# A change to a kernel

A Trainium2 kernel in Tile. Each change is traced through the code before it is run; then its result is given, and at the end why.

## The inputs

The reference program's inputs, by name, type and shape:

~~~text
x: float32 [128, 32, 128]
itok_B_0_8: int32 [128]
itok_B_0_2: int32 [128]
L0_cond_W1: float32 [10, 128, 32]
L0_cond_b1: float32 [10, 32]
L0_cond_W2: float32 [10, 32, 128]
L0_cond_b2: float32 [10, 128]
L0_cond_gamma: float32 [10, 128]
L0_cond_beta: float32 [10, 128]
L0_ffn_w_gate: float32 [512, 128]
L0_ffn_w_up: float32 [512, 128]
L0_ffn_w_down: float32 [128, 512]
L1_cond_wi: float32 [5, 128, 512]
L1_cond_wo: float32 [5, 512, 128]
L1_cond_swi: float32 [2, 128, 512]
L1_cond_swo: float32 [2, 512, 128]
L1_cond_g1: float32 [384, 128]
L1_cond_g2: float32 [128, 3]
L1_ffn_ln1_g: float32 [128]
L1_ffn_ln1_b: float32 [128]
L1_ffn_w_qkv: float32 [128, 384]
L1_ffn_b_qkv: float32 [384]
L1_ffn_w_o: float32 [128, 128]
L1_ffn_b_o: float32 [128]
L1_ffn_ln2_g: float32 [128]
L1_ffn_ln2_b: float32 [128]
L1_ffn_gate_w: float32 [128, 8]
L1_ffn_gate_b: float32 [8]
L1_ffn_W1: float32 [8, 128, 512]
L1_ffn_b1: float32 [8, 512]
L1_ffn_W2: float32 [8, 512, 128]
L1_ffn_b2: float32 [8, 128]
~~~

## The kernel

This version passes the check below.

~~~python
from contextlib import ExitStack, nullcontext
import concourse.bass as bass
import concourse.tile as tile
from concourse import mybir
from concourse._compat import with_exitstack
F32 = mybir.dt.float32
BF16 = mybir.dt.bfloat16
I32 = mybir.dt.int32
U32 = mybir.dt.uint32
F32R = mybir.dt.float32r
AF = mybir.ActivationFunctionType
ALU = mybir.AluOpType
AX = mybir.AxisListType
P = 128
D = 128
F = 512
NB = 128
NTOK = 4096
NT = 35
GS = 4
NE = 8
CAPR = 4096 + 640
NBLK = 71
EVERY = 16
LABELS = None
ET = mybir.EngineType
MAN = [ET.Pool]
XR = 130
BIGI = 1000000
MAGIC = 12582912.0
EPS = 1e-5
C_ID = 0
C_TRI = 128
C_M32 = 256
C_BLK = 384
C_MB = 512
C_MH = 516
C_PM = 520
C_PD = 521
C_PI = 522
C_M16 = 524
C_I8 = 528
C_I35 = 536
C_T4 = 571
C_LANG = 608
C_I140 = 704
C_BO = 844
C_NM = 972
C_EB = 1100
C_I71 = 1108
C_N = 1180
def _const():
    import numpy as np
    c = np.zeros((P, C_N), np.float32)
    p = np.arange(P)
    c[:, C_ID : C_ID + P] = np.eye(P)
    c[:, C_TRI : C_TRI + P] = p[:, None] < p[None, :]
    c[:, C_M32 : C_M32 + P] = p[None, :] // 32
    c[:16, C_BLK : C_BLK + P] = (np.arange(16) % 4)[:, None] == (p // 32)[None, :]
    c[:, C_MB : C_MB + 4] = (p // 32)[:, None] == np.arange(4)[None, :]
    c[:, C_MH : C_MH + 4] = ((p // 8) % 4)[:, None] == np.arange(4)[None, :]
    c[:, C_PM] = p % 32
    c[:, C_PD] = p // 32
    c[:, C_PI] = p
    c[:16, C_M16 : C_M16 + 4] = (np.arange(16) // 4)[:, None] == np.arange(4)[None, :]
    c[:, C_I8 : C_I8 + 8] = np.arange(8)
    c[:, C_I35 : C_I35 + 35] = np.arange(35)
    c[:, C_T4 : C_T4 + 35] = 4 * np.arange(35)
    c[:, C_LANG : C_LANG + 96] = -1.0
    for s in (0, 32, 64):
        c[:, C_LANG + s : C_LANG + s + 10] = np.arange(10)
    c[:, C_I140 : C_I140 + 140] = np.arange(140)
    for s in (10, 42, 74):
        c[s, C_BO : C_BO + P] = 1.0
    c[:4, C_NM : C_NM + P] = np.where((p // 32)[None, :] == np.arange(4)[:, None], 0.0, -1e30)
    c[:, C_EB : C_EB + 8] = np.arange(8) * CAPR
    c[:, C_I71 : C_I71 + 71] = np.arange(71)
    return c
@with_exitstack
def kernel_body(
    ctx: ExitStack,
    tc: tile.TileContext,
    x: bass.AP,
    lang: bass.AP,
    typ: bass.AP,
    l0tab: bass.AP,
    biasr: bass.AP,
    wffn: bass.AP,
    wiwo: bass.AP,
    sw: bass.AP,
    g1p: bass.AP,
    wqkv: bass.AP,
    wo4: bass.AP,
    moew: bass.AP,
    misc: bass.AP,
    cst: bass.AP,
    out: bass.AP,
    dbg=None,
):
    nc = tc.nc
    pe, dve, act, pool, sp = nc.tensor, nc.vector, nc.scalar, nc.gpsimd, nc.sync
    ISQ = 1.0 / (8.0 ** 0.5)
    cp = ctx.enter_context(tc.tile_pool(name="cp", bufs=1))
    sm = ctx.enter_context(tc.tile_pool(name="sm", bufs=2))
    ph1 = ctx.enter_context(ExitStack())
    p1 = ph1.enter_context(tc.tile_pool(name="p1", bufs=1))
    p2 = ph1.enter_context(tc.tile_pool(name="p2", bufs=2))
    ps = ph1.enter_context(tc.tile_pool(name="ps", bufs=1, space=bass.MemoryType.PSUM))
    dp = ctx.enter_context(tc.tile_pool(name="dp", bufs=1, space=bass.MemoryType.DRAM))
    xs = dp.tile([NE * CAPR + P, XR], F32, name="xs")
    x2o = dp.tile([NTOK, D], F32, name="x2o")
    ybuf = dp.tile([2 * NTOK, D], F32, name="ybuf")
    uid = [0]
    PB = {"b": 3, "c": 2, "d": 2, "o": 1}
    def PS(tag="b", dt=F32):
        uid[0] += 1
        return ps.tile([P, 512 if dt == F32 else 1024], dt, tag=tag, name=f"ps{uid[0]}", bufs=PB[tag])
    def sb(pl, shape, dt=F32, tag=None, **kw):
        uid[0] += 1
        return pl.tile(shape, dt, tag=tag, name=f"{tag}_{uid[0]}", **kw)
    def mm(o, l, r, s=True, e=True):
        return pe.matmul(o, l, r, start=s, stop=e)
    def after(ins, prev):
        for q in prev:
            tc.add_manual_dep(
                ins.ins,
                q.ins.name,
                mybir.DependencyInfo(mybir.DependencyClass.Sync, mybir.DependencyReason.DATA),
                reason="scattered rows",
            )
    def disjoint(ins, prev):
        for q in prev:
            tc.declare_no_dep(ins.ins, q.ins, reason="disjoint rows")
    def behind(lst, k):
        return tc.issue_after(lst[-k].ins) if len(lst) >= k else nullcontext()
    wld = []
    c = cp.tile([P, C_N], F32, name="cst_sb")
    lab = cp.tile([P, 2], I32, name="lab")
    sp.dma_start(lab[:, 0:1], lang)
    sp.dma_start(lab[:, 1:2], typ)
    sp.dma_start(c, cst)
    wf = p1.tile([P, 3 * F], F32, name="wf", tag="pr")
    sp.dma_start(wf, wffn)
    bt = p1.tile([96, 384], F32, name="bt", tag="bt")
    pool.memset(bt, 0.0)
    for s in (0, 32, 64):
        sp.dma_start(bt[s : s + 11, :], biasr)
    mi = cp.tile([P, 26], F32, name="mi")
    sp.dma_start(mi, misc)
    wsi = p1.tile([P, 2 * F], F32, name="wsi", tag="hs")
    sp.dma_start(wsi, sw[:, 0 : 2 * F])
    wso = cp.tile([P, 2 * F], F32, name="wso")
    sp.dma_start(wso, sw[:, 2 * F : 4 * F])
    swh = cp.tile([P, 2 * F], F32R, name="swh")
    swl = cp.tile([P, 2 * F], F32R, name="swl")
    wg1 = cp.tile([P, 3 * D], F32, name="wg1")
    sp.dma_start(wg1, g1p)
    wq = cp.tile([P, 3 * D], F32, name="wq")
    sp.dma_start(wq, wqkv)
    wo = cp.tile([P, 4 * D], F32, name="wo")
    sp.dma_start(wo, wo4)
    BQ, BK, BV, G1, B1, G2, B2 = range(7)
    GW, GB, W2G = 7, 15, 23
    ident = c[:, C_ID : C_ID + P]
    identb = cp.tile([P, P], BF16, name="identb")
    dve.tensor_copy(identb, ident)
    trib = cp.tile([P, P], BF16, name="trib")
    dve.tensor_copy(trib, c[:, C_TRI : C_TRI + P])
    ones = cp.tile([P, P], F32, name="ones")
    pool.memset(ones, 1.0)
    onesb = cp.tile([P, P], BF16, name="onesb")
    pool.memset(onesb, 1.0)
    bob = cp.tile([96, P], BF16, name="bob")
    dve.tensor_copy(bob, c[0:96, C_BO : C_BO + P])
    nmb = cp.tile([4, P], BF16, name="nmb")
    dve.tensor_copy(nmb, c[0:4, C_NM : C_NM + P])
    blkb = cp.tile([4, P], BF16, name="blkb")
    dve.tensor_copy(blkb, c[0:4, C_BLK : C_BLK + P])
    mhalf = cp.tile([P, GS], F32, name="mhalf")
    pool.memset(mhalf, -0.5)
    ebase = cp.tile([P, GS], F32, name="ebase")
    pool.memset(ebase, 2.718281828459045)
    labf = cp.tile([P, 2], F32, name="labf")
    dve.tensor_copy(labf, lab)
    oht = cp.tile([P, 5], F32, name="oht")
    dve.tensor_scalar(oht, c[:, C_I8 : C_I8 + 5], labf[:, 1:2], None, ALU.is_equal)
    psa = PS()
    mm(psa[:, 0:5], c[:, C_TRI : C_TRI + P], oht)
    mm(psa[:, 8:13], ones, oht)
    pc = cp.tile([P, 5], F32, name="pc")
    dve.tensor_scalar(pc, psa[:, 8:13], 0.25, 0.375, ALU.mult, ALU.add)
    dve.tensor_scalar(pc, pc, MAGIC, None, ALU.add)
    dve.tensor_scalar(pc, pc, MAGIC, 4.0, ALU.subtract, ALU.mult)
    st5 = cp.tile([P, 6], F32, name="st5")
    dve.memset(st5[:, 0:1], 0.0)
    for e in range(5):
        dve.tensor_add(st5[:, e + 1 : e + 2], st5[:, e : e + 1], pc[:, e : e + 1])
    rk = cp.tile([P, 5], F32, name="rk")
    dve.tensor_add(rk, psa[:, 0:5], st5[:, 0:5])
    dve.tensor_mul(rk, rk, oht)
    pos = cp.tile([P, 4], F32, name="pos")
    dve.tensor_reduce(pos[:, 0:1], rk, AX.X, ALU.add)
    dve.tensor_scalar(pos[:, 1:2], pos[:, 0:1], 0.25, -0.375, ALU.mult, ALU.add)
    dve.tensor_scalar(pos[:, 1:2], pos[:, 1:2], MAGIC, None, ALU.add)
    dve.tensor_scalar(pos[:, 1:2], pos[:, 1:2], MAGIC, None, ALU.subtract)
    dve.scalar_tensor_tensor(pos[:, 2:3], pos[:, 1:2], -4.0, pos[:, 0:1], ALU.mult, ALU.add)
    selq = cp.tile([P, P], F32, name="selq")
    dve.tensor_scalar(selq, c[:, C_M32 : C_M32 + P], pos[:, 2:3], None, ALU.is_equal)
    et = cp.tile([P, 3, NT], F32, name="et")
    dve.tensor_scalar(et[:, 2, :], c[:, C_I35 : C_I35 + NT], pos[:, 1:2], None, ALU.is_equal)
    dve.tensor_scalar(et[:, 0, :], et[:, 2, :], c[:, C_PI : C_PI + 1], None, ALU.mult)
    dve.tensor_scalar(et[:, 1, :], et[:, 2, :], labf[:, 0:1], None, ALU.mult)
    psb = PS()
    mm(psb[:, 0 : 3 * NT], selq, et.rearrange("p a t -> p (a t)"))
    xif = cp.tile([P, NT], F32, name="xif")
    dve.tensor_scalar(xif, psb[:, 0:NT], 32.0, c[:, C_PM : C_PM + 1], ALU.mult, ALU.add)
    xidx = cp.tile([P, NT], I32, name="xidx")
    dve.tensor_copy(xidx, xif)
    widx = cp.tile([P, NT], I32, name="widx")
    dve.tensor_scalar(widx, psb[:, NT : 2 * NT], 32.0, c[:, C_PM : C_PM + 1], ALU.mult, ALU.add)
    valid = cp.tile([P, NT], F32, name="valid")
    dve.tensor_copy(valid, psb[:, 2 * NT : 3 * NT])
    inv = cp.tile([P, NT], F32, name="inv")
    dve.tensor_scalar(inv, valid, -float(BIGI), float(BIGI), ALU.mult, ALU.add)
    oidx = cp.tile([P, NT], I32, name="oidx")
    dve.tensor_add(oidx, xif, inv)
    te = cp.tile([P, NT], F32, name="te")
    dve.tensor_scalar(te, c[:, C_T4 : C_T4 + NT], st5[:, 1:2], None, ALU.is_ge)
    for e in range(2, 5):
        dve.scalar_tensor_tensor(te, c[:, C_T4 : C_T4 + NT], st5[:, e : e + 1], te, ALU.is_ge, ALU.add)
    tei = cp.tile([P, NT], I32, name="tei")
    dve.tensor_copy(tei, te)
    ohl = cp.tile([P, 96], F32, name="ohl")
    dve.tensor_scalar(ohl, c[:, C_LANG : C_LANG + 96], labf[:, 0:1], None, ALU.is_equal)
    pm = cp.tile([P, 4 * NT], F32, name="pm")
    dve.tensor_scalar(pm, c[:, C_I140 : C_I140 + 4 * NT], pos[:, 0:1], None, ALU.is_equal)
    psc = PS()
    mm(psc[0:96, 0 : 4 * NT], ohl, pm)
    ohs = cp.tile([96, 4 * NT], BF16, name="ohs")
    dve.tensor_copy(ohs, psc[0:96, 0 : 4 * NT])
    b3 = cp.tile([96, 384], BF16, name="b3")
    dve.tensor_copy(b3[0:32, :], bt[0:32, :])
    bh = p1.tile([96, 384], BF16, name="bh", tag="bh")
    for s in (32, 64):
        q = slice(s, s + 32)
        dve.tensor_copy(bh[q, :], bt[q, :])
        dve.tensor_sub(bt[q, :], bt[q, :], bh[q, :])
    dve.tensor_copy(b3[32:64, :], bt[32:64, :])
    dve.tensor_copy(bh[64:96, :], bt[64:96, :])
    dve.tensor_sub(b3[64:96, :], bt[64:96, :], bh[64:96, :])
    wt = cp.tile([P, 3 * F], BF16, name="wt")
    wm = cp.tile([P, 16], F32, name="wm")
    dve.tensor_reduce(wm[:, 0:3], wf.rearrange("p (a f) -> p a f", a=3), AX.X, ALU.add, apply_absolute_value=True)
    psd = PS()
    mm(psd[:, 0:3], ones, wm[:, 0:3])
    dve.tensor_scalar(wm[:, 3:6], psd[:, 0:3], 1.0 / (D * F), 1e-5, ALU.mult, ALU.max)
    dve.reciprocal(wm[:, 6:9], wm[:, 3:6])
    dve.tensor_scalar(wm[:, 9:12], wm[:, 3:6], 1.0 / 127.0, None, ALU.mult)
    for i in range(3):
        q = slice(i * F, (i + 1) * F)
        dve.tensor_scalar(wf[:, q], wf[:, q], wm[:, 6 + i : 7 + i], MAGIC, ALU.mult, ALU.add)
    dve.tensor_scalar(wf, wf, MAGIC, 1.0, ALU.subtract, ALU.min)
    dve.tensor_scalar(wt, wf, -1.0, None, ALU.max)
    act.copy(swh, wsi)
    dve.tensor_sub(swl, wsi, swh.bitcast(F32))
    bqm = cp.tile([P, 8], F32, name="bqm")
    dve.tensor_scalar(bqm[:, 0:4], c[:, C_MB : C_MB + 4], mi[:, BQ : BQ + 1], None, ALU.mult)
    dve.tensor_scalar(bqm[:, 4:8], c[:, C_MH : C_MH + 4], mi[:, BK : BK + 1], None, ALU.mult)
    def lnstats(src, n, tag):
        stt = sb(sm, [P, GS, 6], tag=tag + "s")
        mv = sb(sm, [P, GS, 2], tag=tag + "m")
        for j in range(n):
            dve.bn_stats(stt[:, j, :], src[:, j, :])
            dve.bn_aggr(mv[:, j, :], stt[:, j, :])
        r = sb(sm, [P, GS], tag=tag + "r")
        pool.tensor_scalar(r[:, 0:n], mv[:, 0:n, 1], EPS, 1.0, ALU.add, ALU.mult)
        pool.tensor_tensor(r[:, 0:n], r[:, 0:n], mhalf[:, 0:n], ALU.pow)
        return mv, r
    run = cp.tile([P, 1, 8], F32, name="run0")
    dve.tensor_copy(run[:, 0, :], c[:, C_EB : C_EB + 8])
    run = run[:, 0, :]
    xs_sc = []
    x2_sc = []
    fills = []
    zf = cp.tile([P, 4, XR], F32, name="zf")
    pool.memset(zf, 0.0)
    pool.memset(zf[:, :, XR - 1].bitcast(I32), BIGI)
    dmy = sp.dma_start(xs[NE * CAPR : NE * CAPR + P, :], zf[:, 0, :])
    NG = (NT + GS - 1) // GS
    st = {"run": run}
    def group(g):
        t0 = g * GS
        n = min(GS, NT - t0)
        N = n * P
        T = [slice(j * P, (j + 1) * P) for j in range(n)]
        xg = sb(p2, [P, GS, D], tag="xg")
        wg = sb(p2, [P, GS, 257], tag="wg")
        for j in range(n):
            t = t0 + j
            pool.indirect_dma_start(
                out=xg[:, j, :], out_offset=None, in_=x[:, :],
                in_offset=bass.IndirectOffsetOnAxis(ap=xidx[:, t : t + 1], axis=0),
            )
            if g and j % 2:
                yield
        for j in range(n):
            t = t0 + j
            pool.indirect_dma_start(
                out=wg[:, j, :], out_offset=None, in_=l0tab[:, :],
                in_offset=bass.IndirectOffsetOnAxis(ap=widx[:, t : t + 1], axis=0),
            )
            if g and j % 2:
                yield
        ohx = sb(p2, [96, F], BF16, tag="ohx")
        pool.tensor_scalar(
            ohx[:, 0:N].rearrange("p (s k) -> p s k", k=32),
            ohs[:, 4 * t0 : 4 * (t0 + n)].unsqueeze(2).to_broadcast([96, 4 * n, 32]),
            1.0, 0.0, ALU.mult, ALU.add,
        )
        yield
        yield
        pX = PS("b")
        for j in range(n):
            pe.transpose(pX[:, T[j]], xg[:, j, :], ident)
        xT = sb(p1, [P, F], tag="xT")
        act.copy(xT[:, 0:N], pX[:, 0:N])
        pW = PS("b")
        for j in range(n):
            pe.transpose(pW[:, T[j]], wg[:, j, 0:D], ident)
        w1T = sb(p1, [P, F], tag="w1T")
        act.copy(w1T[:, 0:N], pW[:, 0:N])
        yield
        pH = PS("b")
        for j in range(n):
            mm(pH[:, T[j]], w1T[:, T[j]], xT[:, T[j]], True, False)
            mm(pH[:, T[j]], nmb, blkb, False, True)
        hT = sb(p1, [P, F], tag="hT")
        for j in range(n):
            act.activation(hT[:, T[j]], pH[:, T[j]], AF.Relu, bias=wg[:, j, 256:257])
        yield
        pY = PS("b")
        for j in range(n):
            mm(pY[:, T[j]], hT[:, T[j]], wg[:, j, D : 2 * D], True, False)
            mm(pY[:, T[j]], ohx[:, T[j]], b3[:, 0:D], False, True)
        y = sb(p1, [P, GS, D], tag="y")
        dve.tensor_add(y[:, 0:n, :], pY[:, 0:N].rearrange("p (j d) -> p j d", d=D), xg[:, 0:n, :])
        mv, rs = lnstats(y, n, "l0")
        yield
        for jj in range(0, n, 2):
            pG = PS("b")
            for j in range(jj, min(jj + 2, n)):
                mm(pG[:, (j - jj) * 256 : (j - jj) * 256 + 256], ohx[:, T[j]], b3[:, D : 3 * D])
            for j in range(jj, min(jj + 2, n)):
                o = (j - jj) * 256
                dve.scalar_tensor_tensor(y[:, j, :], y[:, j, :], mv[:, j, 0:1], pG[:, o : o + D], ALU.subtract, ALU.mult)
                dve.scalar_tensor_tensor(y[:, j, :], y[:, j, :], rs[:, j : j + 1], pG[:, o + D : o + 256], ALU.mult, ALU.add)
        yield
        s1 = sb(sm, [P, 6, GS], tag="s1")
        dve.tensor_reduce(s1[:, 0, 0:n], y[:, 0:n, :], AX.X, ALU.max, apply_absolute_value=True)
        dve.tensor_scalar(s1[:, 0, 0:n], s1[:, 0, 0:n], 1e-5, None, ALU.max)
        dve.reciprocal(s1[:, 1, 0:n], s1[:, 0, 0:n])
        dve.tensor_scalar(s1[:, 1, 0:n], s1[:, 1, 0:n], 127.0, None, ALU.mult)
        dve.tensor_scalar(s1[:, 2, 0:n], s1[:, 0, 0:n], wm[:, 9:10], None, ALU.mult)
        dve.tensor_scalar(s1[:, 3, 0:n], s1[:, 0, 0:n], wm[:, 10:11], None, ALU.mult)
        for j in range(n):
            dve.tensor_scalar(y[:, j, :], y[:, j, :], s1[:, 1, j : j + 1], MAGIC, ALU.mult, ALU.add)
        yq = sb(p1, [P, GS, D], BF16, tag="yq")
        act.activation(yq[:, 0:n, :], y[:, 0:n, :], AF.Copy, bias=-MAGIC)
        yield
        pQ = PS("b", BF16)
        for j in range(n):
            pe.transpose(pQ[:, T[j]], yq[:, j, :], identb)
        qT = sb(p1, [P, F], BF16, tag="qT")
        dve.tensor_copy(qT[:, 0:N], pQ[:, 0:N])
        yield
        pr = sb(p1, [P, GS, F], tag="pr")
        s2 = sb(sm, [P, 4, GS], tag="s2")
        for j in range(n):
            pg = PS("b")
            mm(pg, qT[:, T[j]], wt[:, 0:F])
            pu = PS("b")
            mm(pu, qT[:, T[j]], wt[:, F : 2 * F])
            gt = sb(p2, [P, F], tag="gt")
            act.activation(gt, pg, AF.Silu, scale=s1[:, 2, j : j + 1])
            dve.tensor_mul(pr[:, j, :], pu, gt)
            dve.tensor_reduce(s2[:, 0, j : j + 1], pr[:, j, :], AX.X, ALU.max, apply_absolute_value=True)
            yield
        dve.tensor_mul(s2[:, 0, 0:n], s2[:, 0, 0:n], s1[:, 3, 0:n])
        dve.tensor_scalar(s2[:, 0, 0:n], s2[:, 0, 0:n], 1e-5, None, ALU.max)
        dve.reciprocal(s2[:, 1, 0:n], s2[:, 0, 0:n])
        dve.scalar_tensor_tensor(s2[:, 1, 0:n], s2[:, 1, 0:n], 127.0, s1[:, 3, 0:n], ALU.mult, ALU.mult)
        dve.tensor_scalar(s2[:, 2, 0:n], s2[:, 0, 0:n], wm[:, 11:12], None, ALU.mult)
        nqs = []
        for j in range(n):
            dve.tensor_scalar(pr[:, j, :], pr[:, j, :], s2[:, 1, j : j + 1], MAGIC, ALU.mult, ALU.add)
            nq = sb(p2, [P, F], BF16, tag="nq", bufs=4)
            pool.tensor_scalar(nq, pr[:, j, :], -MAGIC, 1.0, ALU.add, ALU.mult)
            nqs.append(nq)
        yield
        yield
        wld_ = []
        for j in range(n):
            w = sb(p2, [P, 2 * F], tag="wiwo", bufs=4)
            with behind(wld, 6):
                v = sp.value_load(tei[0:1, t0 + j : t0 + j + 1], min_val=0, max_val=4)
            wld.append(sp.dma_start(w, wiwo[bass.ds(v, 1), :, :].rearrange("a p f -> p (a f)")))
            wld_.append(w)
        x1 = sb(p2, [P, GS, D], tag="x1", bufs=3)
        pD = PS("b")
        nTs = []
        for j in range(n + 1):
            if j < n:
                pN = PS("b", BF16)
                for k in range(4):
                    pe.transpose(pN[:, k * P : (k + 1) * P], nqs[j][:, k * P : (k + 1) * P], identb)
                nT = sb(p2, [P, F], BF16, tag="nT")
                act.copy(nT, pN[:, 0:F])
                nTs.append(nT)
            if j:
                for k in range(4):
                    mm(pD[:, T[j - 1]], nTs[j - 1][:, k * P : (k + 1) * P], wt[:, 2 * F + k * P : 2 * F + (k + 1) * P], k == 0, k == 3)
            yield
        for j in range(n):
            dve.scalar_tensor_tensor(x1[:, j, :], pD[:, T[j]], s2[:, 2, j : j + 1], xg[:, j, :], ALU.mult, ALU.add)
        if dbg:
            sp.dma_start(dbg["x1"][t0 * P : t0 * P + N].rearrange("(j p) d -> p j d", p=P), x1[:, 0:n, :])
        for _ in range(4 - n):
            yield
            yield
        yield
        pT = PS("c")
        for j in range(n):
            pe.transpose(pT[:, T[j]], x1[:, j, :], ident)
        x1T = sb(p1, [P, F], tag="x1T")
        act.copy(x1T[:, 0:N], pT[:, 0:N])
        xh = sb(p1, [P, F], F32R, tag="xh")
        dve.tensor_copy(xh[:, 0:N], x1T[:, 0:N])
        xl = sb(p1, [P, F], F32R, tag="xl")
        dve.tensor_sub(xl[:, 0:N], x1T[:, 0:N], xh[:, 0:N].bitcast(F32))
        yield
        hs = sb(p1, [P, 2, 4, F], tag="hs")
        hes = []
        E = sb(p1, [P, GS, 3 * D], tag="E")
        tk = sb(sm, [16, 3 * D], tag="tk")
        def eo1(j):
            ph = PS("c")
            for k in range(4):
                mm(ph[:, k * P : (k + 1) * P], wld_[j][:, k * P : (k + 1) * P], x1T[:, T[j]])
            he = sb(p2, [P, F], tag="he", bufs=3)
            act.activation(he, ph, AF.Relu)
            hes.append(he)
        for s in range(2):
            for k in range(4):
                ph = PS("c")
                q = slice(s * F + k * P, s * F + (k + 1) * P)
                mm(ph[:, 0:N], swl[:, q], xh[:, 0:N], True, False)
                mm(ph[:, 0:N], swh[:, q], xl[:, 0:N], False, False)
                mm(ph[:, 0:N], swh[:, q], xh[:, 0:N], False, True)
                act.activation(hs[:, s, k, 0:N], ph[:, 0:N], AF.Relu)
                if s and k in (0, 2):
                    eo1(k // 2)
                yield
        for j in range(n):
            pE = PS("c")
            for s in range(2):
                for k in range(4):
                    mm(pE[:, (s + 1) * D : (s + 2) * D], hs[:, s, k, T[j]], wso[:, s * F + k * P : s * F + (k + 1) * P], k == 0, k == 3)
            yield
            for k in range(4):
                mm(pE[:, 0:D], hes[j][:, k * P : (k + 1) * P], wld_[j][:, F + k * P : F + (k + 1) * P], k == 0, k == 3)
            act.copy(E[:, j, :], pE[:, 0 : 3 * D])
            sp.dma_start(tk[4 * j : 4 * j + 4, :], E[0:P:32, j, :])
            if j + 2 < n:
                eo1(j + 2)
            yield
        for _ in range(4 - n):
            yield
            yield
        yield
        yield
        m = 4 * n
        pk = PS("c")
        for i in range(3):
            pe.transpose(pk[:, i * 16 : i * 16 + m], tk[0:m, i * D : (i + 1) * D], ident[0:m, 0:m])
        tkT = sb(sm, [P, 48], tag="tkT")
        for i in range(3):
            dve.tensor_copy(tkT[:, i * 16 : i * 16 + m], pk[:, i * 16 : i * 16 + m])
        yield
        pk = PS("c")
        for i in range(3):
            mm(pk[0:m, 0:D], tkT[:, i * 16 : i * 16 + m], wg1[:, i * D : (i + 1) * D], i == 0, i == 2)
        gh = sb(sm, [16, D], tag="gh")
        dve.tensor_scalar(gh[0:m, :], pk[0:m, 0:D], 0.0, None, ALU.max)
        yield
        pk = PS("c")
        pe.transpose(pk[:, 0:m], gh[0:m, :], ident[0:m, 0:m])
        ghT = sb(sm, [P, 16], tag="ghT")
        dve.tensor_copy(ghT[:, 0:m], pk[:, 0:m])
        yield
        pk = PS("c")
        mm(pk[0:m, 0:3], ghT[:, 0:m], mi[:, W2G : W2G + 3])
        gs = sb(sm, [16, 16], tag="gs")
        dve.tensor_reduce(gs[0:m, 0:1], pk[0:m, 0:3], AX.X, ALU.max, negate=True)
        dve.tensor_scalar(gs[0:m, 1:4], pk[0:m, 0:3], gs[0:m, 0:1], None, ALU.add)
        pool.tensor_tensor(gs[0:m, 1:4], ebase[0:m, 0:3], gs[0:m, 1:4], ALU.pow)
        dve.tensor_reduce(gs[0:m, 4:5], gs[0:m, 1:4], AX.X, ALU.add)
        dve.reciprocal(gs[0:m, 5:6], gs[0:m, 4:5])
        dve.tensor_scalar(gs[0:m, 1:4], gs[0:m, 1:4], gs[0:m, 5:6], None, ALU.mult)
        gm = sb(sm, [16, GS, 3], tag="gm")
        dve.tensor_mul(
            gm[0:m],
            gs[0:m, 1:4].unsqueeze(1).to_broadcast([m, GS, 3]),
            c[0:m, C_M16 : C_M16 + GS].unsqueeze(2).to_broadcast([m, GS, 3]),
        )
        yield
        pk = PS("c")
        mm(pk[:, 0:12], c[0:m, C_BLK : C_BLK + P], gm[0:m].rearrange("p a b -> p (a b)"))
        wk = sb(sm, [P, GS, 3], tag="wk")
        dve.tensor_copy(wk.rearrange("p a b -> p (a b)"), pk[:, 0:12])
        z = sb(p2, [P, GS, D], tag="z")
        for j in range(n):
            dve.tensor_scalar(z[:, j, :], E[:, j, 0:D], wk[:, j, 0:1], None, ALU.mult)
            dve.scalar_tensor_tensor(z[:, j, :], E[:, j, D : 2 * D], wk[:, j, 1:2], z[:, j, :], ALU.mult, ALU.add)
            dve.scalar_tensor_tensor(z[:, j, :], E[:, j, 2 * D : 3 * D], wk[:, j, 2:3], z[:, j, :], ALU.mult, ALU.add)
        if dbg:
            sp.dma_start(dbg["z"][t0 * P : t0 * P + N].rearrange("(j p) d -> p j d", p=P), z[:, 0:n, :])
        mv, rs = lnstats(z, n, "l1")
        zn = sb(p1, [P, GS, D], tag="zn")
        for j in range(n):
            dve.tensor_scalar(zn[:, j, :], z[:, j, :], mv[:, j, 0:1], rs[:, j : j + 1], ALU.subtract, ALU.mult)
        yield
        yield
        yield
        pT = PS("d")
        for j in range(n):
            pe.transpose(pT[:, T[j]], zn[:, j, :], ident)
        zT = sb(p1, [P, F], tag="zT")
        act.activation(zT[:, 0:N], pT[:, 0:N], AF.Identity, bias=mi[:, B1 : B1 + 1], scale=mi[:, G1 : G1 + 1])
        yield
        pq = PS("d")
        mm(pq[:, 0:N], wq[:, 0:D], zT[:, 0:N])
        qm = sb(p1, [P, 4, F], tag="qm")
        for i in range(4):
            act.activation(qm[:, i, 0:N], pq[:, 0:N], AF.Identity, bias=bqm[:, i : i + 1], scale=c[:, C_MB + i : C_MB + i + 1])
        yield
        pk = PS("d")
        mm(pk[:, 0:N], wq[:, D : 2 * D], zT[:, 0:N])
        kb = sb(p1, [P, 4, F], tag="kb")
        for i in range(4):
            dve.tensor_scalar(kb[:, i, 0:N], pk[:, 0:N], c[:, C_MH + i : C_MH + i + 1], bqm[:, 4 + i : 5 + i], ALU.mult, ALU.add)
        yield
        pv = PS("d")
        for j in range(n):
            mm(pv[:, T[j]], zT[:, T[j]], wq[:, 2 * D : 3 * D])
        vm = sb(p1, [P, 4, F], tag="vm")
        yield
        for i in range(4):
            act.activation(vm[:, i, 0:N], pv[:, 0:N], AF.Copy, scale=c[:, C_MB + i : C_MB + i + 1])
        ATs = []
        Us = []
        pO = PS("o")
        for r in range(2 * n + 8):
            if r % 2 == 0 and r // 2 < n:
                j = r // 2
                pS = PS("d")
                for b in range(4):
                    tok = slice(j * P + 32 * b, j * P + 32 * b + 32)
                    for i in range(4):
                        mm(pS[32 * b : 32 * b + 32, i * P : (i + 1) * P], qm[:, i, tok], kb[:, :, tok])
                mx = sb(sm, [P, 3, 16], tag="mx")
                S3 = pS.rearrange("p (h k) -> p h k", k=32)
                dve.tensor_reduce(mx[:, 0, :], S3, AX.X, ALU.max)
                A = sb(p2, [P, F], tag="A")
                A3 = A.rearrange("p (h k) -> p h k", k=32)
                dve.tensor_tensor(A3, S3, mx[:, 0, :].unsqueeze(2).to_broadcast([P, 16, 32]), ALU.subtract)
                act.activation(A, A, AF.Exp, scale=ISQ)
                dve.tensor_reduce(mx[:, 1, :], A3, AX.X, ALU.add)
                dve.reciprocal(mx[:, 2, :], mx[:, 1, :])
                pool.tensor_tensor(A3, A3, mx[:, 2, :].unsqueeze(2).to_broadcast([P, 16, 32]), ALU.mult)
                AT = sb(p2, [P, F], tag="AT", bufs=3)
                dve.transpose(AT, A)
                ATs.append(AT)
            if r % 2 and 0 <= (r - 5) // 2 < n:
                j = (r - 5) // 2
                pU = PS("d")
                for i in range(4):
                    for b in range(4):
                        mm(pU[32 * i : 32 * i + 32, b * P : (b + 1) * P], vm[:, b, j * P + 32 * i : j * P + 32 * i + 32], ATs[j][:, i * P : (i + 1) * P])
                U = sb(p2, [P, 4, 4, 32], tag="U", bufs=3)
                act.activation(U.rearrange("p h b q -> p b h q"), pU.rearrange("p (b h q) -> p b h q", b=4, h=4), AF.Identity, bias=mi[:, BV : BV + 1])
                Us.append(U)
            if r % 2 and 0 <= (r - 7) // 2 < n:
                j = (r - 7) // 2
                for i in range(4):
                    mm(pO[:, T[j]], Us[j][:, i, :, :].rearrange("p b q -> p (b q)"), wo[:, i * D : (i + 1) * D], i == 0, False)
                mm(pO[:, T[j]], bob, b3[:, 0:D], False, True)
            yield
        for _ in range(4 - n):
            yield
            yield
        x2 = sb(p2, [P, GS, D], tag="x2")
        dve.tensor_add(x2[:, 0:n, :], pO[:, 0:N].rearrange("p (j d) -> p j d", d=D), z[:, 0:n, :])
        if dbg:
            sp.dma_start(dbg["x2"][t0 * P : t0 * P + N].rearrange("(j p) d -> p j d", p=P), x2[:, 0:n, :])
        mv, rs = lnstats(x2, n, "l2")
        row = sb(p2, [P, 2, GS, XR], tag="row")
        for j in range(n):
            dve.tensor_scalar(row[:, 0, j, 0:D], x2[:, j, :], mv[:, j, 0:1], rs[:, j : j + 1], ALU.subtract, ALU.mult)
        pool.tensor_scalar(row[:, 1, 0:n, 0:D], row[:, 0, 0:n, 0:D], 1.0, 0.0, ALU.mult, ALU.add)
        xb = sb(p1, [P, GS, D], tag="xb")
        pool.tensor_tensor(xb[:, 0:n, :], x1[:, 0:n, :], x2[:, 0:n, :], ALU.add)
        for j in range(n):
            t = t0 + j
            s = pool.indirect_dma_start(
                out=x2o[:, :], out_offset=bass.IndirectOffsetOnAxis(ap=oidx[:, t : t + 1], axis=0),
                in_=xb[:, j, :], in_offset=None, bounds_check=NTOK - 1, oob_is_err=False,
            )
            disjoint(s, x2_sc)
            x2_sc.append(s)
            if j % 2:
                yield
        yield
        pT = PS("d")
        for j in range(n):
            pe.transpose(pT[:, T[j]], row[:, 0, j, 0:D], ident)
        h2T = sb(p1, [P, F], tag="h2T")
        act.activation(h2T[:, 0:N], pT[:, 0:N], AF.Identity, bias=mi[:, B2 : B2 + 1], scale=mi[:, G2 : G2 + 1])
        yield
        pL = PS("d")
        for j in range(n):
            mm(pL[:, j * 8 : j * 8 + 8], h2T[:, T[j]], mi[:, GW : GW + 8])
        L = sb(sm, [P, GS, 8], tag="L")
        dve.tensor_add(L[:, 0:n, :], pL[:, 0 : 8 * n].rearrange("p (j e) -> p j e", e=8), mi[:, GB : GB + 8].unsqueeze(1).to_broadcast([P, n, 8]))
        mx8 = sb(sm, [P, GS, 8], tag="mx8")
        ix8 = sb(sm, [P, GS, 8], U32, tag="ix8")
        for j in range(n):
            dve.max(mx8[:, j, :], L[:, j, :])
            dve.max_index(ix8[:, j, :], mx8[:, j, :], L[:, j, :])
        ixf = sb(sm, [P, GS, 2], tag="ixf")
        dve.tensor_copy(ixf[:, 0:n, :], ix8[:, 0:n, 0:2])
        O = sb(sm, [P, 2, GS, 8], tag="O")
        for k in range(2):
            dve.tensor_tensor(
                O[:, k, 0:n, :],
                c[:, C_I8 : C_I8 + 8].unsqueeze(1).to_broadcast([P, n, 8]),
                ixf[:, 0:n, k].unsqueeze(2).to_broadcast([P, n, 8]),
                ALU.is_equal,
            )
        Ov = sb(sm, [P, GS, 8], tag="Ov")
        dve.tensor_add(Ov[:, 0:n, :], O[:, 0, 0:n, :], O[:, 1, 0:n, :])
        Ob = sb(sm, [P, GS, 8], BF16, tag="Ob")
        dve.tensor_mul(Ob[:, 0:n, :], Ov[:, 0:n, :], valid[:, t0 : t0 + n].unsqueeze(2).to_broadcast([P, n, 8]))
        e2 = sb(sm, [P, 4, GS], tag="e2")
        dve.tensor_sub(e2[:, 0, 0:n], mx8[:, 0:n, 1], mx8[:, 0:n, 0])
        pool.tensor_tensor(e2[:, 1, 0:n], ebase[:, 0:n], e2[:, 0, 0:n], ALU.pow)
        dve.tensor_scalar(e2[:, 2, 0:n], e2[:, 1, 0:n], 1.0, None, ALU.add)
        dve.reciprocal(e2[:, 3, 0:n], e2[:, 2, 0:n])
        dve.tensor_copy(row[:, 0, 0:n, D], e2[:, 3, 0:n])
        dve.tensor_mul(row[:, 1, 0:n, D], e2[:, 1, 0:n], e2[:, 3, 0:n])
        yield
        pR = PS("d")
        Obf = Ob[:, 0:n, :].rearrange("p j e -> p (j e)")
        mm(pR[:, 0 : 8 * n], trib, Obf)
        mm(pR[:, 32 : 32 + 8 * n], onesb, Obf)
        runs = sb(sm, [P, GS + 1, 8], tag="runs")
        dve.tensor_copy(runs[:, 0, :], st["run"])
        for j in range(n):
            dve.tensor_add(runs[:, j + 1, :], runs[:, j, :], pR[:, 32 + 8 * j : 40 + 8 * j])
        st["run"] = runs[:, n, :]
        RB = sb(sm, [P, GS, 8], tag="RB")
        dve.tensor_add(RB[:, 0:n, :], pR[:, 0 : 8 * n].rearrange("p (j e) -> p j e", e=8), runs[:, 0:n, :])
        ds_ = sb(sm, [P, 2, GS], tag="ds")
        dsi = sb(sm, [P, 2, GS], I32, tag="dsi")
        for k in range(2):
            dve.tensor_mul(O[:, k, 0:n, :], O[:, k, 0:n, :], RB[:, 0:n, :])
            dve.tensor_reduce(ds_[:, k, 0:n], O[:, k, 0:n, :], AX.X, ALU.add)
            dve.tensor_add(dsi[:, k, 0:n], ds_[:, k, 0:n], inv[:, t0 : t0 + n])
            dve.tensor_scalar(row[:, k, 0:n, D + 1].bitcast(I32), xif[:, t0 : t0 + n], float(k * NTOK), None, ALU.add)
        for j in range(n):
            for k in range(2):
                s = pool.indirect_dma_start(
                    out=xs[:, :], out_offset=bass.IndirectOffsetOnAxis(ap=dsi[:, k, j : j + 1], axis=0),
                    in_=row[:, k, j, :], in_offset=None, bounds_check=NE * CAPR - 1, oob_is_err=False,
                )
                disjoint(s, xs_sc + [dmy])
                after(s, fills)
                xs_sc.append(s)
            yield
        if g == NG - 2:
            ri = sm.tile([P, 8], I32, name="ri", tag="ri")
            dve.tensor_copy(ri, st["run"])
            for e in range(NE):
                v = sp.value_load(ri[0:1, e : e + 1], min_val=0, max_val=e * CAPR + NTOK)
                f = sp.dma_start(xs[bass.ds(v, 4 * P), :].rearrange("(p k) d -> p (k d)", p=P), zf.rearrange("p k d -> p (k d)"))
                disjoint(f, xs_sc + fills + [dmy])
                fills.append(f)
        yield
    def weave(gens, every):
        live = []
        k = 0
        while gens or live:
            if gens and k % every == 0:
                live.append(gens.pop(0))
            for q in list(live):
                if LABELS is not None:
                    LABELS.append((nc.next_id(), q.__name__, q.gi_frame.f_locals.get("g", q.gi_frame.f_locals.get("i")), q.gi_frame.f_lineno, k))
                try:
                    next(q)
                except StopIteration:
                    live.remove(q)
            k += 1
    with tc.manual_schedule(engines=set(MAN)):
        weave([group(g) for g in range(NG)], EVERY)
    run = st["run"]
    ph1.close()
    mc = ctx.enter_context(tc.tile_pool(name="mc", bufs=1, reuse_waits="tile"))
    m2 = ctx.enter_context(tc.tile_pool(name="m2", bufs=2, reuse_waits="tile"))
    m3 = ctx.enter_context(tc.tile_pool(name="m3", bufs=4, reuse_waits="tile"))
    mp = ctx.enter_context(tc.tile_pool(name="mp", bufs=8, space=bass.MemoryType.PSUM, reuse_waits="tile"))
    wmoe = mc.tile([P, NE, 1156], F32, name="wmoe")
    for e in range(NE):
        sp.dma_start(wmoe[:, e, :], moew[e])
    bk = mc.tile([P, 3, 8], F32, name="bk")
    dve.tensor_sub(bk[:, 0, :], run, c[:, C_EB : C_EB + 8])
    dve.tensor_scalar(bk[:, 0, :], bk[:, 0, :], 1.0 / P, 127.5 / 256.0, ALU.mult, ALU.add)
    dve.tensor_scalar(bk[:, 0, :], bk[:, 0, :], MAGIC, None, ALU.add)
    dve.tensor_scalar(bk[:, 0, :], bk[:, 0, :], MAGIC, None, ALU.subtract)
    dve.tensor_copy(bk[:, 1, 0:1], bk[:, 0, 0:1])
    for e in range(1, 8):
        dve.tensor_add(bk[:, 1, e : e + 1], bk[:, 1, e - 1 : e], bk[:, 0, e : e + 1])
    dve.tensor_scalar(bk[:, 2, :], bk[:, 0, :], -float(P), float(CAPR), ALU.mult, ALU.add)
    be = mc.tile([P, 3, NBLK], F32, name="be")
    i71 = c[:, C_I71 : C_I71 + NBLK]
    dve.tensor_scalar(be[:, 0, :], i71, bk[:, 1, 0:1], None, ALU.is_ge)
    dve.tensor_scalar(be[:, 1, :], be[:, 0, :], bk[:, 2, 0:1], None, ALU.mult)
    for e in range(1, 8):
        dve.tensor_scalar(be[:, 2, :], i71, bk[:, 1, e : e + 1], None, ALU.is_ge)
        dve.tensor_add(be[:, 0, :], be[:, 0, :], be[:, 2, :])
        dve.scalar_tensor_tensor(be[:, 1, :], be[:, 2, :], bk[:, 2, e : e + 1], be[:, 1, :], ALU.mult, ALU.add)
    dve.scalar_tensor_tensor(be[:, 1, :], i71, float(P), be[:, 1, :], ALU.mult, ALU.add)
    bei = mc.tile([P, 2, NBLK], I32, name="bei")
    dve.tensor_scalar(bei[:, 0, :], be[:, 0, :], 7.0, None, ALU.min)
    dve.tensor_scalar(bei[:, 1, :], be[:, 1, :], float(NE * CAPR), None, ALU.min)
    y_sc = []
    xld = []
    wcp = []
    def block(i):
        xb = sb(m3, [P, XR], tag="mxb", bufs=12)
        with behind(xld, 6):
            v = sp.value_load(bei[0:1, 1, i : i + 1], min_val=0, max_val=NE * CAPR)
        ld = sp.dma_start(xb, xs[bass.ds(v, P), :])
        xld.append(ld)
        if i == 0:
            after(ld, xs_sc + fills + [dmy])
        w = sb(m3, [P, 1156], tag="mw")
        with behind(wcp, 4):
            ve = dve.value_load(bei[0:1, 0, i : i + 1], min_val=0, max_val=7)
        wcp.append(dve.tensor_copy(w, wmoe[:, bass.ds(ve, 1), :].rearrange("p a f -> p (a f)")))
        yield
        yield
        pT = mp.tile([P, 512], F32, tag="mp", name=f"pT{i}")
        pe.transpose(pT[:, 0:P], xb[:, 0:D], ident)
        hT = sb(m3, [P, P], tag="mhT")
        act.activation(hT, pT[:, 0:P], AF.Identity, bias=mi[:, B2 : B2 + 1], scale=mi[:, G2 : G2 + 1])
        yield
        ph = mp.tile([P, 512], F32, tag="mp", name=f"ph{i}")
        for k in range(4):
            mm(ph[:, k * P : (k + 1) * P], w[:, k * P : (k + 1) * P], hT)
        h = sb(m3, [P, F], tag="mh")
        for k in range(4):
            act.activation(h[:, k * P : (k + 1) * P], ph[:, k * P : (k + 1) * P], AF.Relu, bias=w[:, 1152 + k : 1153 + k])
        yield
        yield
        py = mp.tile([P, 512], F32, tag="mp", name=f"py{i}")
        for k in range(4):
            mm(py[:, 0:D], h[:, k * P : (k + 1) * P], w[:, F + k * P : F + (k + 1) * P], k == 0, k == 3)
        yt = sb(m3, [P, D], tag="myt", bufs=8)
        dve.tensor_add(yt, py[:, 0:D], w[:, 1024:1152])
        act.activation(yt, yt, AF.Copy, scale=xb[:, D : D + 1])
        s = pool.indirect_dma_start(
            out=ybuf[:, :], out_offset=bass.IndirectOffsetOnAxis(ap=xb[:, D + 1 : D + 2].bitcast(I32), axis=0),
            in_=yt, in_offset=None, bounds_check=2 * NTOK - 1, oob_is_err=False,
        )
        disjoint(s, y_sc)
        y_sc.append(s)
        yield
    weave([block(i) for i in range(NBLK)], 1)
    for q in range(8):
        a = sb(m2, [P, F], tag="ta", bufs=8)
        b = sb(m2, [P, F], tag="tb")
        d = sb(m2, [P, F], tag="td")
        ld = sp.dma_start(a, x2o[q * 512 : (q + 1) * 512, :].rearrange("(p k) d -> p (k d)", p=P))
        if q == 0:
            after(ld, x2_sc)
        ld = sp.dma_start(b, ybuf[q * 512 : (q + 1) * 512, :].rearrange("(p k) d -> p (k d)", p=P))
        if q == 0:
            after(ld, y_sc)
        sp.dma_start(d, ybuf[NTOK + q * 512 : NTOK + (q + 1) * 512, :].rearrange("(p k) d -> p (k d)", p=P))
        dve.tensor_add(a, a, b)
        dve.tensor_add(a, a, d)
        sp.dma_start(out.rearrange("b s d -> (b s) d")[q * 512 : (q + 1) * 512, :].rearrange("(p k) d -> p (k d)", p=P), a)
def _pack(inputs):
    import numpy as np
    a = {k: np.asarray(v) for k, v in inputs.items()}
    r = {}
    r["x"] = a["x"].reshape(NTOK, D)
    r["lang"] = a["itok_B_0_8"].reshape(NB, 1)
    r["typ"] = a["itok_B_0_2"].reshape(NB, 1)
    w1 = a["L0_cond_W1"].transpose(0, 2, 1).reshape(320, D)
    w2 = a["L0_cond_W2"].reshape(320, D)
    r["l0tab"] = np.concatenate([w1, w2, a["L0_cond_b1"].reshape(320, 1)], 1)
    z = np.zeros((1, 256), np.float32)
    r["biasr"] = np.concatenate(
        [
            np.concatenate([a["L0_cond_b2"], a["L0_cond_gamma"], a["L0_cond_beta"]], 1),
            np.concatenate([a["L1_ffn_b_o"].reshape(1, D), z], 1),
        ],
        0,
    )
    def chunk(w):
        return w.reshape(4, P, D).transpose(1, 0, 2).reshape(P, 4 * D)
    r["wffn"] = np.concatenate([a["L0_ffn_w_gate"].T, a["L0_ffn_w_up"].T, chunk(a["L0_ffn_w_down"].T)], 1)
    r["wiwo"] = np.stack([np.concatenate([a["L1_cond_wi"][e], chunk(a["L1_cond_wo"][e])], 1) for e in range(5)])
    r["sw"] = np.concatenate([a["L1_cond_swi"][0], a["L1_cond_swi"][1], chunk(a["L1_cond_swo"][0]), chunk(a["L1_cond_swo"][1])], 1)
    r["g1p"] = a["L1_cond_g1"].reshape(3, P, D).transpose(1, 0, 2).reshape(P, 3 * D)
    r["wqkv"] = a["L1_ffn_w_qkv"]
    wo4 = np.zeros((P, 4, D), np.float32)
    for i in range(4):
        sel = (np.arange(P) // 8) % 4 == i
        wo4[sel, i, :] = a["L1_ffn_w_o"][sel]
    r["wo4"] = wo4.reshape(P, 4 * D)
    r["moew"] = np.stack(
        [
            np.concatenate(
                [
                    a["L1_ffn_W1"][e],
                    chunk(a["L1_ffn_W2"][e]),
                    np.broadcast_to(a["L1_ffn_b2"][e][None, :], (P, D)),
                    a["L1_ffn_b1"][e].reshape(4, P).T,
                ],
                1,
            )
            for e in range(NE)
        ]
    )
    col = [a["L1_ffn_b_qkv"].reshape(3, P).T]
    col += [a["L1_ffn_" + k].reshape(P, 1) for k in ("ln1_g", "ln1_b", "ln2_g", "ln2_b")]
    col += [a["L1_ffn_gate_w"], np.broadcast_to(a["L1_ffn_gate_b"][None, :], (P, NE)), a["L1_cond_g2"]]
    r["misc"] = np.concatenate(col, 1)
    r["cst"] = _const()
    return {k: np.ascontiguousarray(v) for k, v in r.items()}
_OUTS = [((128, 32, 128), "float32")]
def kernel(**inputs):
    import numpy as _np
    import concourse.bacc as _bacc
    import concourse.tile as _tile
    from concourse import mybir as _mybir
    from concourse.bass_utils import run_bass_kernel_spmd as _run
    nc = _bacc.Bacc("TRN2", target_bir_lowering=False, num_devices=1)
    arrays, args = {}, []
    for name, a in _pack(inputs).items():
        arrays[f"in_{name}_dram"] = a
        args.append(nc.dram_tensor(f"in_{name}_dram", a.shape, _mybir.dt.from_np(a.dtype), kind="ExternalInput").ap())
    for i, (shape, dtype) in enumerate(_OUTS):
        dt = _mybir.dt.from_np(_np.dtype(dtype))
        args.append(nc.dram_tensor(f"out_{i}_dram", shape, dt, kind="ExternalOutput").ap())
    with _tile.TileContext(nc) as tc:
        kernel_body(tc, *args)
    r = _run(nc, [arrays], core_ids=[0])
    got = tuple(r.results[0][f"out_{i}_dram"] for i in range(len(_OUTS)))
    return got[0]
~~~

## The check

Each version is built for the chip and then run in the instruction-level simulator with its race detector on. The run must end, and the outputs must be finite and agree with the reference within bounds. A version can fail by a data race, a semaphore race, a deadlock, NaN or inf, wrong values, a read of memory that it has not written, or a refusal by the build. The simulator fills memory that was never written with NaN and refuses most reads of bytes that still belong to an earlier tile. Tile gives a tile its slot at its first write; tiles of one tag take their slots in the order in which the code first writes them, while other ready work may be reordered; a deadlock over slots is found when the kernel is built.

## Change 1, to the kernel above

~~~diff
--- before.py
+++ after.py
@@ -24,7 +24,7 @@
 EVERY = 16
 LABELS = None
 ET = mybir.EngineType
-MAN = [ET.Pool]
+MAN = [ET.Pool, ET.DVE, ET.Activation]
 XR = 130
 BIGI = 1000000
 MAGIC = 12582912.0
~~~

### Trace

1. The diff has one hunk. `MAN = [ET.Pool]` becomes `[ET.Pool, ET.DVE, ET.Activation]`. `MAN` feeds `tc.manual_schedule(engines=set(MAN))` around `weave([group(g) ...], EVERY)`. No buffer, tag, shape or index changes. It alters the issue order of DVE and ACT in phase 1: they now follow the code order of the woven generators. PE and SP stay with the scheduler. `block(i)` lies outside the context.

2. The hazard to look for follows from this. If group g+b first writes a tag of b bufs before group g's last access in code order, and that access sits behind the write on a fixed engine, neither moves. Each group is therefore counted in `next` calls. Group g starts at k = 16g, and older groups run first within a k.

3. Calls for a full group (n=4, g>0):
   - x gathers 0-1, wg gathers 2-3, ohx 4, pX/xT 6, pH 7, pY/y 8, pG 9, s1/yq 10, qT 11.
   - pr 12-15, nq 16, wld and the pN/pD loop 18-22, x1 written 23.
   - x1T 24, hs 25-32, pE/E 33-40, pk/tkT 43, gh 44, ghT 45, gs 46, z/zn 47.
   - zT 50, qm 51, kb 52, pv 53, vm and r=0 at 54, r=15 at 69, x2/row/xb 70, h2T 73, gate 74, pR and scatters 75-78.

4. Do the one-buffer tags survive a distance of 16? `hs` is written from 25 and last read by PE at 39, and the next write comes at 41. `E` runs 34 to 47, next 50. `x1T` runs 24 to 36 (`eo1(3)`), next 40. `vm` runs 54 to 65, next 70. `qm` runs 51 to 60, next 67. `pr` runs 12 to 16, next 28. All of these fit between full groups.

5. Two or more buffers: `z` runs 47 to 70, next 79. `xg` runs 0 to 23, next 32. `row` runs 70 to 78, next 102. `AT` with 3 bufs is written at r=2j and read at r=2j+5, so j=3 at r=6 follows the read at r=5. `he` with 3 bufs: j=3 is written at 36, after he0 is read at 34. `x1` has bufs=3 and runs from 23 to its read in `pool.tensor_tensor(xb..., x1..., x2..., ALU.add)` at 70. The third next group writes at 48+23 = 71. That is a margin of one call.

6. PSUM: `o` is first written at r=7, call 61, and read at 70, next 77. `pD` is first written at 19 and read at 23, with the other two `b` slots serving pN and pX. `pE` is held 39 to 40, when the next group's first `c` tile comes after the older group's `act.copy(E...)`. None of these blocks.

7. Group 0 skips the four gather yields, so it runs 4 calls early, which only widens its distance to group 1. The last group is different: g=8, t0=32, n=3. Its calls:
   - call 0: x j=0,1. Call 1: x j=2 without a yield, then wg j=0,1. Call 2: wg j=2 and ohx. Call 3 is empty. Call 4: pX.
   - pH 5, pY 6, pG 7, yq 8, qT 9, pr 10-12, nq 13, empty 14.
   - pN/pD loop over n+1=4 trips: 15-18. x1 written at 19.
   
   The padding `for _ in range(4 - n)` stands after the x1 write, so it does not delay that write.

8. Does the x1 margin of one call hold there? Group 8 writes x1 at k = 128+19 = 147. Group 5 started at k=80, and its x2 and xb come at k = 80+70 = 150. The write now precedes the read in code order by three steps.

9. Slots at k=147: x1 of group 5 is read until 150, of group 6 (written 119) until 166, and of group 7 (written 135) until 182. All three slots are taken. The group 8 `dve.scalar_tensor_tensor(x1[:, j, :], ...)` needs the release of group 5's x1, which follows the Pool `xb` of group 5. That needs `dve.tensor_add(x2[:, 0:n, :], ...)` of group 5, a DVE instruction at k=150, queued behind the x1 write of k=147. The cycle closes on DVE. With only Pool in `MAN`, DVE could place x2 first.

10. Remaining places for group 8, whose later calls run about two early: hs is written at 16+23 = 39, and group 7's last PE read in call 39 comes first since it is older. E at 32+16 = 48 follows 47. vm at 68 follows 65. These close. No data order is dropped, since dependencies are still tracked.

11. Forecast: a wait cycle over the `x1` slots, certain on any order that keeps DVE in code order, found when the kernel is built. No other fault comes earlier. The residual doubt is how strictly the manual order binds.

Verdict before the run: it deadlocks (chance of passing: 6 in 100).

### Result

The version deadlocked.

~~~text
DeadlockException: Deadlock detected!
Tile x1_1083_5948 (needed by I-6062, InstTensorScalarPtr from kernel.py::424) is waiting for a slot of tag 'x1' of pool 'p2' (bufs=3); all of that tag's slots are held by x1_648_3599, x1_798_4420, x1_948_5244.
If the tiles on a line above must be live at the same time, raise bufs= for their tag or give some of them another tag.
  line 867, in kernel: with _tile.TileContext(nc) as tc:
~~~

## Trying a fix

Step 9 found this cycle: I-6062 is group 8's `x1` write on DVE, x1_1083 its tile, and x1_648, x1_798, x1_948 are groups 5, 6 and 7. The repair must put that write behind group 5's call 70, at k=150; yields before it need no SBUF.

~~~diff
--- before.py
+++ after.py
@@ -421,11 +421,13 @@
                     mm(pD[:, T[j - 1]], nTs[j - 1][:, k * P : (k + 1) * P], wt[:, 2 * F + k * P : 2 * F + (k + 1) * P], k == 0, k == 3)
             yield
+        for _ in range(4 - n):
+            yield
+            yield
+            yield
+            yield
         for j in range(n):
             dve.scalar_tensor_tensor(x1[:, j, :], pD[:, T[j]], s2[:, 2, j : j + 1], xg[:, j, :], ALU.mult, ALU.add)
         if dbg:
             sp.dma_start(dbg["x1"][t0 * P : t0 * P + N].rearrange("(j p) d -> p j d", p=P), x1[:, 0:n, :])
-        for _ in range(4 - n):
-            yield
-            yield
         yield
         pT = PS("c")
~~~

Four yields move group 8's `x1` write from call 19 to 23, k=151, after group 5's `xb` at k=150. Later calls then match a full group: x1T 24, E 34, z 47, vm 54, x2 70. Buffer space is unchanged. `pD` is held four calls longer, when no later group needs tag `b`. A second slot cycle hidden by the first remains the main risk, though the recount shows none. Chance of passing: 88 in 100.

The patched version passed the check.

The build found no slot deadlock and the simulated run passed; it was not run on a chip. The patch cures the cycle and leaves `MAN` as changed; it gives up group 8's early `x1` write and adds two net steps to that group. The try's "must put that write behind group 5's call 70" is too strong: a fourth `x1` buffer would also open the cycle, though it is untested and fits only once SBUF is freed elsewhere, since the phase 1 pools leave less than its 2,048 bytes a partition.

## Why change 1 failed

A slot can be reused only after its last reader. On an engine held to code order, an instruction that waits for that slot must not stand ahead of one that leads to the reader. The message shows group 8's `x1` write waiting while groups 5, 6 and 7 hold all three slots. It does not name the add to `x2` that stands behind that write on DVE; that half comes from the code's order, and the pass after only yields were moved and added bears it out. Before the change only Pool was held to code order, so DVE could take group 5's add first.

On a chip. The build stops while the instructions are being ordered, so no program exists and nothing reaches a chip.

The trace in hindsight. Steps 7 to 9 decided it, and they hold on recount. The doubt left in step 11, how strictly the manual order binds, is settled for DVE: it bound firmly enough to close the cycle. Step 10's margins for group 8 are those of the failing version; in the patched version that group runs at a full group's calls from the `x1` write to `x2`. Whether `ET.Activation` alone would pass is not run.

To carry over. When an engine is pinned to code order over interleaved generators, compare each tag's write step with the last-read step `bufs` tiles earlier, and recount for the short last group, whose missing yields move its writes ahead. A write that comes before that read closes a cycle only where the read, or something it needs, is held behind the write, for example by a pinned order.
